# A change to a kernel

A Trainium2 kernel in raw Bass. Each change is traced through the code before it is run; then its result is given, and at the end why.

## The inputs

From the reference program:

~~~python
kernel_name = 'mk_vit_tower_cls_d2_tok_img768_r4_66144b'
~~~

The reference program's inputs, by name, type and shape:

~~~text
x: float32 [32, 3, 64, 64]
cls_tok: float32 [1, 1, 192]
L0_tok_W: float32 [192, 768]
L0_tok_b: float32 [192]
L0_attn_w_qkv: float32 [192, 576]
L0_attn_b_qkv: float32 [576]
L0_attn_w_l: float32 [12, 12]
L0_attn_b_l: float32 [12]
L0_attn_w_w: float32 [12, 12]
L0_attn_b_w: float32 [12]
L0_attn_w_proj: float32 [192, 192]
L0_attn_b_proj: float32 [192]
L0_ffn_norm_scale: float32 [192]
L0_ffn_gate_w: float32 [16, 192]
L0_ffn_gate_b: float32 [16]
L0_ffn_mlp1_w: float32 [16, 768, 192]
L0_ffn_mlp1_b: float32 [16, 768]
L0_ffn_mlp2_w: float32 [16, 192, 384]
L0_ffn_mlp2_b: float32 [16, 192]
L1_attn_Wb: float32 [192, 192]
L1_attn_bb: float32 [192]
L1_attn_Wd: float32 [192, 1]
L1_attn_bd: float32 [1]
L1_attn_Wi: float32 [192, 192]
L1_attn_bi: float32 [192]
L1_attn_gamma: float32 [192]
L1_attn_beta: float32 [192]
L1_ffn_router_w: float32 [192, 8]
L1_ffn_wi: float32 [8, 192, 768]
L1_ffn_wo: float32 [8, 768, 192]
~~~

## The kernel

This version passes the check below. Parts that the changes do not touch are left out, as marked.

~~~python
import math
from contextlib import ExitStack
import concourse.bass as bass
from concourse import mybir
F32 = mybir.dt.float32
F32R = mybir.dt.float32r
BF16 = mybir.dt.bfloat16
I32 = mybir.dt.int32
ALU = mybir.AluOpType
ACT = mybir.ActivationFunctionType
AX_X = mybir.AxisListType.X
IMAGES, PATCHES, DIM = 32, 16, 192
SEQ = PATCHES + 1
TOKENS = IMAGES * SEQ
IMG_TILE = 7
TILE = IMG_TILE * SEQ
NTILES = -(-IMAGES // IMG_TILE)
TILE_IMGS = [min(IMG_TILE, IMAGES - IMG_TILE * i) for i in range(NTILES)]
ROWS = [n * SEQ for n in TILE_IMGS]
HALF = TOKENS // 2
PAD_A = IMAGES // 2 - 2 * IMG_TILE
PAD_B = IMG_TILE - PAD_A
KA, KB = 128, DIM - 128
PIX = 768
PIXC = PIX // 128
# ... lines 26 to 29 left out
E0, F0, TOPK = 16, 384, 4
E1, F1 = 8, 768
# ... lines 32 to 34 left out
C0, C1 = F0 // 128, F1 // 128
W1C = 768
W2C0, W2C1 = C0 * DIM, C1 * DIM
# ... lines 38 to 53 left out
PK2, PK2_COLS = layout([
    ("scale", DIM), ("gb", E0), ("b1", E0 * 6), ("ball", 7), ("gamma", DIM), ("beta", DIM), ("sel", NBLK),
    ("wall_a", 7 * NBLK), ("gate_a", E0), ("rout_a", E1), ("wall_b", 7 * NBLK), ("gate_b", E0), ("rout_b", E1)])
COMB_HL, COMB_EXACT = 80, 96
COMB_ROWS = COMB_EXACT + E0
SPLIT2 = 2 * (7 * NBLK + E0 + E1)
RW, RW_COLS = layout([
    ("ones", 128), ("bv", DIM), ("bw", HEADS * SEQ), ("b2", DIM)])
def build(nc, xp, tokw, rows, pk1, pk2, w0, w1, out):
    ctx = ExitStack()
    with ctx:
# ... lines 65 to 86 left out
        gl = sb("gl", [128, NTILES, E0])
# ... lines 88 to 90 left out
        gexp = sb("gexp", [128, NTILES, E0])
        top8 = sb("top8", [128, NTILES, 8])
        tops = sb("tops", [128, NTILES, 8])
        rest = sb("rest", [128, NTILES, E0])
        same = [sb("same", [128, NTILES, E1])]
        count = sb("count", [128, NTILES])
        comb = sb("comb", [128, NTILES, E0])
# ... lines 98 to 116 left out
        b1x = sb("b1x", [128, E0 * 6])
        xs = sb("xs", [128, 2, TOKENS], F32R)
        xa_lo = sb("xa_lo", [128, TOKENS], F32R)
        xa_hi, xb_hl = xs[:, 0, :], xs[:, 1, :]
        p2_hl = sb("p2_hl", [128, 2, SPLIT2], F32R)
        p2_hi, p2_lo = p2_hl[:, 0, :], p2_hl[:, 1, :]
        raw1 = [sb(f"raw1_{k}", [128, 2 * W1C]) for k in range(2)]
        raw2 = [sb(f"raw2_{k}", [128, W2C1]) for k in range(2)]
        w1_hi = [sb(f"w1_hi{k}", [128, 2 * W1C], F32R) for k in range(2)]
        w1_lo = [sb(f"w1_lo{k}", [128, 2 * W1C], F32R) for k in range(2)]
# ... lines 127 to 173 left out
        hid_hi = [sb(f"hid_hi{k}", [128, C0, TOKENS], F32R, stack=late) for k in range(2)]
        hid_lo = [sb(f"hid_lo{k}", [128, C0, TOKENS], F32R, stack=late) for k in range(2)]
        w2_hi = [sb(f"w2_hi{k}", [128, 2 * W2C1], F32R, stack=late) for k in range(2)]
        lin = [sb("lin0", [128, C0, TOKENS], stack=late)]
        gact = [sb("gact0", [128, C0, TOKENS], stack=late)]
        comb_bc = sb("comb_bc", [128, E0, TOKENS], stack=late)
        comb_t = sb("comb_t", [E0, TOKENS], stack=late)
        comb_hl = sb("comb_hl", [COMB_HL, TOKENS], F32R, stack=late)
        lin.append(sb("lin1", [128, C0, TOKENS], stack=late))
        gact.append(sb("gact1", [128, C0, TOKENS], stack=late))
# ... lines 184 to 195 left out
        comb_dram = nc.dram_tensor("comb_dram", (E0, TOKENS), F32).ap()
        ps = ctx.enter_context(nc.psum_tensor("ps", [128, 8, 512], F32))
# ... lines 198 to 203 left out
        def p2_parts(name):
            (a, n), (b, _) = PK2[name + "_a"], PK2[name + "_b"]
            o = PK2["wall_a"][0]
            return [t[:, c - o:c - o + n] for t in (p2_hi, p2_lo) for c in (a, b)]
# ... lines 208 to 210 left out
        def tile_cols(i):
            return slice(TILE * i, TILE * i + ROWS[i])
# ... lines 213 to 217 left out
        tr = [dict(mm=sem(f"tr{k}_mm"), act=sem(f"tr{k}_act"), dve=sem(f"tr{k}_dve")) for k in range(5)]
# ... lines 219 to 225 left out
        wq_split, p2_split, v_out, qkv_in, bv_in = (sem(n) for n in ("wq_split", "p2_split", "v_out", "qkv_in", "bv_in"))
        wq_low = sem("wq_low")
        rt = [dict(mm=sem(f"rt{k}_mm"), shift=sem(f"rt{k}_shift"), exp=sem(f"rt{k}_exp")) for k in range(2)]
# ... lines 229 to 233 left out
        moe = [dict(raw1=[sem(f"m{k}_raw1_{j}") for j in range(2)], raw2=[sem(f"m{k}_raw2_{j}") for j in range(2)],
                    **{n: sem(f"m{k}_{n}") for n in names})
               for k, names in enumerate((
                   ("w1_hi", "w1_lo", "w2_hi", "w2_lo", "up", "gact", "lin", "scaled", "clamp", "aval", "hid_hi", "hid_lo", "down"),
                   ("w1_hi", "w1_lo", "w2_hi", "w2_lo", "up", "hid_hi", "hid_lo", "down", "y_act", "y_dve")))]
# ... lines 239 to 249 left out
        shift4, habs_ready = sem("shift4"), sem("habs_ready")
        stored = sem("stored")
        SORT_BANKS = ((0, 1, 2), (3, 4, 5))
        COUNT_BANK, PLACE_BANK = 3, 7
        UP_BANKS = (0, 1, 2, 6)
        Y_BANKS = ((4, 5), (3, 7))
        ROWS_IN = 16 * (2 + COMB_HL // E0)
        FINAL_BANKS = (0, 1, 2, 6, 3)
        ACC_BANKS = (0, 1, 2, 3)
# ... lines 259 to 264 stand in the diff
        MIXED_BANKS = (1, 2, 3, 4)
# ... lines 266 to 272 stand in the diff
        WQ_PARTS = (slice(0, DIM), slice(DIM, 2 * DIM), slice(2 * DIM, 3 * DIM))
        wq_raw = pk1_sb[:, QKV_AT].rearrange("p (c n) -> p c n", c=2)
        GATE_MAX = LIMIT / (1.0 + math.exp(-1.702 * LIMIT))
        LAYERS = [
            dict(E=E0, C=C0, W2=W2C0, dram=w0, s=moe[0]),
            dict(E=E1, C=C1, W2=W2C1, dram=w1, s=moe[1]),
        ]
        def periods(eng, n_experts, period, ahead=2):
            period(0, 0, 0, 0, True, True)
# ... lines 282 to 290 left out
        def _(sp):
# ... lines 292 to 294 left out
            for i in range(1, NTILES):
                cols = slice(PIXC * TILE * i, PIXC * (TILE * i + ROWS[i]))
                sp.dma_start(xp_sb[:, cols], xp[:, cols]).then_inc(xp_in[i], 16)
            sp.dma_start(pk1_sb[:, QKV_AT.start:QKV_TAIL.start], pk1[:, QKV_AT.start:QKV_TAIL.start]).then_inc(qkv_in, 16)
            for half in (slice(0, KB), slice(KB, 128)):
                sp.dma_start(pk1_sb[half, QKV_TAIL], pk1[0:KB, QKV_TAIL]).then_inc(qkv_in, 16)
# ... lines 301 to 303 left out
            for at in range(0, COMB_HL, E0):
                sp.dma_start(b2_raw[at:at + E0, :], rows[:, RW["b2"][0]:RW["b2"][0] + DIM]).then_inc(rows_in, 16)
# ... lines 306 to 308 left out
            for half in (slice(0, KB), slice(KB, 128)):
                sp.dma_start(pk2_sb[half, SPLIT2_TAIL], pk2[0:KB, SPLIT2_TAIL]).then_inc(pk2_in, 16)
# ... lines 311 to 317 left out
            for n, layer in enumerate(LAYERS):
                s = layer["s"]
                for k in range(2):
                    if n:
                        sp.wait_ge(LAYERS[0]["s"]["w1_hi"], 2 * (E0 - 1 + k))
                        sp.wait_ge(LAYERS[0]["s"]["w1_lo"], 2 * (E0 - 1 + k))
                    load1(layer, layer["dram"], k, k)
                    if n:
                        sp.wait_ge(LAYERS[0]["s"]["w2_hi"], E0 - 1 + k)
                        sp.wait_ge(LAYERS[0]["s"]["w2_lo"], 2 * (E0 - 1 + k))
                    load2(layer, layer["dram"], k, k)
                if n == 0:
                    with sp.Fori(0, E0 // 2 - 1) as i:
                        for k in range(2):
                            sp.wait_ge(s["w1_hi"], 4 * i + 2 * k + 2)
                            sp.wait_ge(s["w1_lo"], 4 * i + 2 * k + 2)
# ... lines 334 to 337 left out
            for b in range(2, BLOCKS):
# ... lines 339 to 342 left out
                sp.wait_ge(s["w1_hi"], 2 * b - 2)
                sp.wait_ge(s["w1_lo"], 2 * b - 2)
# ... lines 345 to 350 left out
        def _(act):
# ... lines 352 to 361 left out
            def high_turned(k, i):
                act.wait_ge(tr[k]["mm"], i + 1)
                act.activation(xs[:, :, tile_cols(i)], ps[:, TURN_BANKS[k][i], 0:256].rearrange("p (c t) -> p c t", c=2)
                               [:, :, 0:ROWS[i]], ACT.Copy).then_inc(tr[k]["act"], 1)
            def split_w1(layer, e, k, pair, reused):
                s = layer["s"]
                act.wait_ge(s["raw1"][k], 16 * pair + 16)
                if reused:
                    act.wait_ge(s["up"], 6 * e - 6)
                for a in (0, W1C):
                    act.activation(w1_hi[k][:, a:a + W1C], raw1[k][:, a:a + W1C], ACT.Copy).then_inc(s["w1_hi"], 1)
# ... lines 373 to 418 left out
            def attended_out(i):
                act.wait_ge(tr[1]["mm"], i + 1)
                act.activation(xt[:, :, tile_cols(i)], ps[:, ATTEND_BANKS[i], 0:256].rearrange("p (c t) -> p c t", c=2)
                               [:, :, 0:ROWS[i]], ACT.Copy).then_inc(tr[1]["act"], 1)
            act.wait_ge(pk2_in, 48)
            act.activation(p2_hi, pk2_sb[:, PK2["wall_a"][0]:PK2_COLS], ACT.Copy).then_inc(p2_split, 1)
# ... lines 425 to 474 left out
            for i, r in enumerate(ROWS):
                act.activation(xn[0:r, i, :], h[0:r, i, 0:DIM], ACT.Identity, scale=rstd[0:r, i:i + 1], bias=xn_off[0:r, i:i + 1])\
                   .then_inc(ln[1]["xn"], 1)
            def exps(k, E):
                act.wait_ge(rt[k]["shift"], 1)
                act.activation((comb if k else gexp)[:, :, 0:E], gexp[:, :, 0:E], ACT.Exp).then_inc(rt[k]["exp"], 1)
            def period0(p, k, pair, age, has_up, has_next):
                layer, s = LAYERS[0], moe[0]
                def gated(c):
                    act.wait_ge(s["up"], 6 * p + 2 * c + 1)
                    if age > 1:
                        act.wait_ge(s["aval"], C0 * p - 2 * C0 + c + 1)
                    act.activation(gact[k][:, c, :].rearrange("p (a b) -> p a b", a=2), ps[:, 4:6, 0:HALF],
                                   ACT.Gelu_apprx_sigmoid, bias=b1x[:, bass.ds(6 * p + c, 1)]).then_inc(s["gact"], 1)
                def linear(c, e, b):
                    act.wait_ge(s["up"], 6 * e + 2 * c + 2)
                    if age > 1:
                        act.wait_ge(s["hid_lo"], C0 * p - 2 * C0 + (c + 1 if c < 2 else 1))
                    act.activation(lin[b][:, c, :].rearrange("p (a b) -> p a b", a=2), ps[:, 6:8, 0:HALF],
                                   ACT.Identity, bias=b1x[:, bass.ds(6 * e + 3 + c, 1)]).then_inc(s["lin"], 1)
                def high(c, e, b, old):
                    act.wait_ge(s["aval"], C0 * e + c + 1)
                    if old:
                        act.wait_ge(s["down"], 6 * e - 6 + 2 * c + 2)
                    act.activation(hid_hi[0][:, c, :], lin[b][:, c, :], ACT.Copy).then_inc(s["hid_hi"], 1)
                def split_w1_half(a):
                    n = moe[0 if has_next else 1]
                    act.wait_ge(n["raw1"][1 - k], 16 * (pair + k) + 16 if has_next else 16)
                    act.wait_ge(s["up"], 6 * p)
                    act.activation(w1_hi[1 - k][:, a:a + W1C], raw1[1 - k][:, a:a + W1C], ACT.Copy).then_inc(n["w1_hi"], 1)
                def split_w2_whole():
                    act.wait_ge(s["raw2"][k], 16 * pair + 16)
                    if age > 1:
                        act.wait_ge(s["down"], 6 * p - 6)
                    act.activation(w2_hi[k][:, 0:2 * W2C0].rearrange("p (c d) -> p c d", c=C0)[:, :, 0:DIM],
                                   raw2[k][:, 0:W2C0].rearrange("p (c d) -> p c d", d=DIM), ACT.Copy).then_inc(s["w2_hi"], 1)
                if age == 0:
# ... lines 512 to 519 left out
                if age == 1:
# ... lines 521 to 549 left out
            exps(0, E0)
            periods(act, E0, period0, 1)
            for hh in range(2):
                act.wait_ge(moe[0]["down"], 6 * E0 - 1 + hh)
                act.activation(acc[:, 0, hh * HALF:(hh + 1) * HALF], ps[:, ACC_BANKS[hh], 0:HALF], ACT.Copy).then_inc(acc_ready, 1)
# ... lines 555 to 582 left out
            def wall_out(func, dst, n, half):
                bank, a = 2 * (n // 2) + half, 64 * (n % 2)
                act.wait_ge(wall_mm, bank // 2 + 1)
                return act.activation(dst, ps[a:a + 64, bank, 0:HALF], func, bias=p2("ball")[a:a + 64, n:n + 1])
# ... lines 587 to 600 left out
            for hh in range(2):
                wall_out(ACT.Sigmoid, dec[64 * hh:64 * hh + 64, :], 3, hh).then_inc(dec_ready, 1)
# ... lines 603 to 608 left out
            for hh in range(2):
                for c in range(2):
                    bank, a, o = 4 + hh, 64 * c, 64 * hh
                    act.wait_ge(wall_mm, bank // 2 + 1)
                    act.activation(rmat[o:o + 64, :, c, 3, :].rearrange("p t b -> p b t"),
                                   ps[a:a + 64, bank, 0:HALF].rearrange(halves, t=SEQ), ACT.Identity,
                                   bias=p2("ball")[a:a + 64, 4 + c:5 + c]).then_inc(inj_ready, 1)
            act.wait_ge(wall_mm, 4)
            for hh in range(2):
                act.activation(rmat[64 * hh:64 * hh + 64, :, 2, 3, :].rearrange("p t b -> p b t"),
                               ps[0:64, 6 + hh, 0:HALF].rearrange(halves, t=SEQ), ACT.Identity,
# ... lines 620 to 645 left out
            for i, r in enumerate(ROWS):
# ... lines 647 to 655 left out
            def split_w2_half(b, n):
                s, k, c = moe[1], b % 2, slice(3 * n, 3 * n + 3)
                act.wait_ge(s["raw2"][k], 16 * (b // 2) + 16)
                if b > 1:
                    act.wait_ge(s["down"], C1 * b - C1)
# ... lines 661 to 667 left out
            def relu(b, j):
                s, n = moe[1], C1 * b + j
                act.wait_ge(s["up"], n + 1)
                if b > 1 and j == 0:
                    act.wait_ge(s["down"], C1 * b - C1)
                act.activation(hid_hi[b % 2][:].rearrange("p c t -> p (c t)")[:, j * HALF:(j + 1) * HALF],
                               ps[:, UP_BANKS[n % 4], 0:HALF], ACT.Relu).then_inc(s["hid_hi"], 1)
            def split_w1_half(b, n):
                s, k, a = moe[1], b % 2, n * W1C
                act.wait_ge(s["raw1"][k], 16 * (b // 2) + 16)
                act.wait_ge(s["up"], C1 * b - C1)
                act.activation(w1_hi[k][:, a:a + W1C], raw1[k][:, a:a + W1C], ACT.Copy).then_inc(s["w1_hi"], 1)
            def y_out(b):
                s = moe[1]
                to = 0 if b == 0 else act.value_load(offs[0:1, b:b + 1], min_val=0, max_val=TOKENS)
                act.wait_ge(s["down"], C1 * b + C1)
                if b:
                    act.wait_ge(s["y_act"], b)
                act.activation(ysrt[:, 0, bass.ds(to, HALF)], ps[:, Y_BANKS[b % 2][0], 0:HALF], ACT.Copy).then_inc(s["y_act"], 1)
# ... lines 687 to 708 left out
        def _(pool):
# ... lines 710 to 733 left out
            pool.wait_ge(ln[0]["xn"], NTILES)
            for i, r in enumerate(ROWS):
                pool.tensor_tensor(h[0:r, i, 0:DIM], h[0:r, i, 0:DIM], p1("bp", r), ALU.add).then_inc(hb_ready, 1)
            pool.wait_ge(ct_ready, 8)
            pool.dma_start(comb_dram[:, :], comb_t[:]).then_inc(comb_out, 16)
            pool.wait_ge(comb_out, 16)
            for n, (a, b) in enumerate(((1, 2), (2, 4), (4, E0))):
                pool.dma_start(comb_bc[:, a:b, :], comb_dram[a:b, :].rearrange("e t -> (e t)").partition_broadcast(128)
# ... lines 742 to 747 stand in the diff
                pool.tensor_tensor(h[0:r, i, 0:DIM], h[0:r, i, 0:DIM], xn[0:r, i, :], ALU.add).then_inc(hx_ready, 1)
                pool.wait_ge(hx_ready, NTILES + 1 + i)
                pool.tensor_tensor(h[0:r, i, 0:DIM], h[0:r, i, 0:DIM], p2("beta", r), ALU.add).then_inc(base2_ready, 1)
            for chain in range(2):
                pool.wait_ge(scan_step[chain], 2 * SEQ - 2)
            pool.memset(xsrt[:, :, TOKENS:].bitcast(F32), 0.0).then_inc(cleared, 1)
            pool.wait_ge(row_ready, 2)
            for i, r in enumerate(ROWS):
# ... lines 756 to 762 left out
            for c, m in enumerate(SORTED):
# ... lines 764 to 767 left out
        def _(dve):
            own = [0]
            def mark(ins):
                own[0] += 1
                ins.then_inc(dve_step, 1)
            def then(ins):
                mark(ins)
# ... lines 775 to 786 left out
            def low_turned(k, i):
                r, bank, cols = ROWS[i], TURN_BANKS[k][i], tile_cols(i)
                dve.wait_ge(tr[k]["act"], i + 1)
                dve.tensor_tensor(xa_lo[:, cols], ps[:, bank, 0:r], xs[:, 0, cols].bitcast(F32), ALU.subtract)\
                   .then_inc(tr[k]["dve"], 1)
                dve.tensor_tensor(xs[KB:128, 1, cols], ps[0:KB, bank, 128:128 + r], xs[0:KB, 1, cols].bitcast(F32),
                                  ALU.subtract).then_inc(tr[k]["dve"], 1)
# ... lines 794 to 805 left out
                    low_turned(t, i)
            def router():
                s, E, top = rt[0], E0, TOPK
                g, x, c = gl[:], gexp[:], comb[:]
                over = [128, NTILES, E]
                def each(v):
                    return v.unsqueeze(2).to_broadcast(over)
                def normalize(v):
                    then(dve.tensor_reduce(gsum[:], v, AX_X, ALU.add))
# ... lines 815 to 821 stand in the diff
                    then(dve.tensor_tensor(g, g, p2("gb").unsqueeze(1).to_broadcast(over), ALU.add))
                    then(dve.tensor_reduce(gmax[:], g, AX_X, ALU.max))
                    dve.tensor_tensor(x, g, each(gmax[:]), ALU.subtract).then_inc(s["shift"], 1)
                def largest():
                    mark(dve.memset(top8[:, :, top:8], 3.0e38))
                    for i in range(NTILES):
                        mark(dve.max(tops[:, i, :], g[:, i, :]))
                    dve.wait_ge(dve_step, own[0])
                    then(dve.tensor_copy(top8[:, :, 0:top], tops[:, :, 0:top]))
                    for i in range(NTILES):
                        mark(dve.match_replace(rest[:, i, :], top8[:, i, :], g[:, i, :], -3.0e38))
                def weights():
                    dve.wait_ge(s["exp"], 1)
                    dve.wait_ge(dve_step, own[0])
                    then(dve.scalar_tensor_tensor(c, rest[:], -1.0e38, x, ALU.is_le, ALU.mult))
                    normalize(c)
                    exact = comb_parts[:, :, COMB_EXACT:COMB_ROWS].bitcast(F32)
                    then(dve.tensor_tensor(exact, c, each(grec[:]), ALU.mult))
                    mark(dve.tensor_copy(comb_parts[:, :, 0:E0], exact))
                    mark(dve.tensor_copy(comb_parts[:, :, 64:64 + E0], exact))
                    dve.wait_ge(dve_step, own[0])
# ... lines 843 to 849 stand in the diff
                r = ROWS[i]
                dve.wait_ge(tok_mm, i + 1)
                then(dve.tensor_tensor(h[0:r, i, 0:DIM], ps[0:r, i, 0:DIM], tokw_sb[0:r, PIXC, :], ALU.add))
            def low_wq(n):
                at = WQ_PARTS[n]
                dve.wait_ge(wq_split, n + 1)
                dve.tensor_tensor(wq_lo[:, :, at], wq_raw[:, :, at], wq_hi[:, :, at].bitcast(F32), ALU.subtract).then_inc(wq_low, 1)
            layer_norm(0, 0, h, embedded, lambda n: low_wq(n) if n < 2 else None)
# ... lines 858 to 878 left out
            def low_w1_first(e, n):
                s, a = moe[0], n * W1C
                dve.wait_ge(s["w1_hi"], 2 * e + n + 1)
                dve.tensor_tensor(w1_lo[e][:, a:a + W1C], raw1[e][:, a:a + W1C], w1_hi[e][:, a:a + W1C].bitcast(F32),
                                  ALU.subtract).then_inc(s["w1_lo"], 1)
# ... lines 884 to 928 left out
            dve.wait_ge(p2_split, 1)
            dve.tensor_tensor(p2_lo, pk2_sb[:, PK2["wall_a"][0]:PK2_COLS], p2_hi.bitcast(F32), ALU.subtract)\
               .then_inc(p2_split, 1)
# ... lines 932 to 964 left out
            dve.tensor_copy(b1v[:, :, 0:C0], p2b[:, :, 0:C0]).then_inc(b1_ready, 1)
            dve.tensor_scalar(b1v[:, :, C0:6], p2b[:, :, C0:6], 1.0, None, ALU.add).then_inc(b1_ready, 1)
# ... lines 967 to 978 left out
            def combine_out():
                dve.wait_ge(ct_mm, NTILES)
                for a, b, to in ((0, COMB_HL, comb_hl), (COMB_EXACT, COMB_ROWS, comb_t)):
                    dve.tensor_copy(to[:, 0:4 * TILE].rearrange("p (t c) -> p t c", t=4),
                                    ps[a:b, 0, :].rearrange("p (t c) -> p t c", t=4)[:, :, 0:TILE]).then_inc(ct_ready, 1)
                    dve.tensor_copy(to[:, 4 * TILE:TOKENS], ps[a:b, 1, 0:ROWS[4]]).then_inc(ct_ready, 1)
            def period0(p, k, pair, age, has_up, has_next):
                s = moe[0]
                def scaled(c, e, b, first=False):
                    dve.wait_ge(s["gact"], C0 * e + c + 1)
# ... lines 989 to 995 left out
                def clamp(c, e, b):
                    dve.wait_ge(s["lin"], C0 * e + c + 1)
                    dve.tensor_scalar(lin[b][:, c, :], lin[b][:, c, :], 1.0 + LIMIT, 1.0 - LIMIT, ALU.min, ALU.max)\
                       .then_inc(s["clamp"], 1)
                def value(c, e, b):
                    dve.wait_ge(s["scaled"], C0 * e + c + 1)
                    dve.wait_ge(s["clamp"], C0 * e + c + 1)
                    dve.tensor_tensor(lin[b][:, c, :], gact[b][:, c, :], lin[b][:, c, :], ALU.mult).then_inc(s["aval"], 1)
                def low(c, e, b, old):
                    dve.wait_ge(s["hid_hi"], C0 * e + c + 1)
                    if old:
                        dve.wait_ge(s["down"], 6 * e - 6 + 2 * c + 2)
                    dve.tensor_tensor(hid_lo[0][:, c, :], lin[b][:, c, :], hid_hi[0][:, c, :].bitcast(F32), ALU.subtract)\
                       .then_inc(s["hid_lo"], 1)
                def low_w1_half(n):
# ... lines 1011 to 1013 left out
                    dve.wait_ge(s["up"], 6 * p)
                    dve.wait_ge(s["w1_hi"], 2 * p + 2 + n + 1)
                    dve.tensor_tensor(w1_lo[1 - k][:, a:a + W1C], raw1[1 - k][:, a:a + W1C],
                                      w1_hi[1 - k][:, a:a + W1C].bitcast(F32), ALU.subtract).then_inc(s["w1_lo"], 1)
                def low_w2_whole(e, b):
                    parts = w2_hi[b][:, 0:2 * W2C0].rearrange("p (c d) -> p c d", c=C0)
# ... lines 1020 to 1025 left out
                if age == 0:
# ... lines 1027 to 1039 left out
                if age == 1:
                    dve.wait_ge(comb_in[0], 16)
                if age == 2:
# ... lines 1043 to 1054 left out
                low(2, p - 1, 1 - k, age > 1)
# ... lines 1056 to 1064 left out
            periods(dve, E0, period0, 1)
            for hh in range(2):
                dve.wait_ge(moe[0]["down"], 6 * E0 - 1 + hh)
                dve.tensor_copy(acc[:, 1, hh * HALF:(hh + 1) * HALF], ps[:, ACC_BANKS[2 + hh], 0:HALF]).then_inc(acc_tail, 1)
# ... lines 1069 to 1095 left out
            def low_w1_of(b, n):
                s, a = moe[1], n * W1C
                dve.wait_ge(s["w1_hi"], 2 * b + n + 1)
                dve.tensor_tensor(w1_lo[b][:, a:a + W1C], raw1[b][:, a:a + W1C], w1_hi[b][:, a:a + W1C].bitcast(F32),
                                  ALU.subtract).then_inc(s["w1_lo"], 1)
            low_w1_of(0, 0)
            low_w1_of(0, 1)
            mark(dve.memset(hs[:, 0:PAD_A], 0.0))
            mark(dve.memset(hs[:, PAD_A + IMAGES // 2:], 0.0))
            def bvec_out(c):
                bank, a = 2 * (c // 2) + 1, 64 * (c % 2)
                dve.wait_ge(wall_mm, bank // 2 + 1)
                dve.tensor_scalar(bvec[64:128, c, :], ps[a:a + 64, bank, 0:HALF], p2("ball")[a:a + 64, c:c + 1], None, ALU.add)\
                   .then_inc(nsq_ready, 1)
            def crossed(n, c, d, sign):
                mark(dve.scalar_tensor_tensor(cross[:, n, :], bvec[:, c, :], sign, bvec[:, d, :], ALU.mult, ALU.mult))
# ... lines 1112 to 1118 left out
            mark(dve.tensor_tensor(nsq[:], bsq[:, 2, :], bsq[:, 1, :], ALU.add))
# ... lines 1120 to 1137 left out
            mark(dve.scalar_tensor_tensor(f_sq[:], sinc[:], 0.5, g_of[:], ALU.mult, ALU.mult))
            then(dve.scalar_tensor_tensor(cos_a[:], sin_h[:], -2.0, sin_h[:], ALU.mult, ALU.mult))
            mark(dve.scalar_tensor_tensor(cos_a[:], cos_a[:], 1.0, dec[:], ALU.add, ALU.mult))
# ... lines 1141 to 1143 left out
            mark(dve.tensor_tensor(fcross[:], cross[:], f_sq[:].unsqueeze(1).to_broadcast(by), ALU.mult))
# ... lines 1145 to 1217 left out
            for i, r in enumerate(ROWS):
                dve.wait_ge(cat_hi, i + 1)
                for to, of in ((slice(DIM, DIM + KB), slice(KA, DIM)), (slice(DIM + KB, 2 * DIM), slice(0, KA))):
                    dve.tensor_tensor(xcat[0:r, i, to], xn[0:r, i, of], xcat[0:r, i, of].bitcast(F32), ALU.subtract)\
# ... lines 1222 to 1225 left out
            dve.wait_ge(rt[1]["mm"], NTILES)
            bank = ps[:, 6, 0:NTILES * 2 * E1].rearrange("p (t a e) -> p t a e", a=2, e=E1)
            mark(dve.tensor_reduce(gl[0:TILE, 0:4, 0:E1], bank[0:TILE, 0:4].rearrange("p t a e -> p t e a"), AX_X, ALU.add))
            then(dve.tensor_reduce(gl[0:ROWS[4], 4:5, 0:E1], bank[0:ROWS[4], 4:5].rearrange("p t a e -> p t e a"), AX_X, ALU.add))
            then(dve.tensor_reduce(gmax[:], g, AX_X, ALU.max))
            dve.tensor_tensor(x, g, gmax[:].unsqueeze(2).to_broadcast(each), ALU.subtract).then_inc(rt[1]["shift"], 1)
            dve.wait_ge(rt[1]["shift"], 1)
# ... lines 1233 to 1242 left out
            for half in range(2):
                for i, r in enumerate(ROWS):
                    cols = slice(half * HALF, (half + 1) * HALF)
                    dve.tensor_scalar(pick[0:r, i, cols], at_row[0:r, cols], place[0:r, i:i + 1], None, ALU.is_equal)\
# ... lines 1247 to 1253 left out
            def low_w2_half(b, n):
                s, k, c = moe[1], b % 2, slice(3 * n, 3 * n + 3)
# ... lines 1256 to 1267 left out
            def overflow():
                dve.wait_ge(offs_ready, 2)
                more, by, to, which = (over[:, n, :] for n in range(4))
# ... lines 1271 to 1273 left out
                then(dve.scalar_tensor_tensor(to, more, float(HALF), by, ALU.is_gt, ALU.mult))
                then(dve.scalar_tensor_tensor(which, more, float(HALF), at_row[0:1, 0:E1], ALU.is_gt, ALU.mult))
                then(dve.tensor_reduce(more[:, 0:1], to, AX_X, ALU.add))
# ... lines 1277 to 1279 left out
            def probability():
                dve.wait_ge(rt[1]["exp"], 1)
                then(dve.tensor_reduce(gsum[:], comb[:, :, 0:E1], AX_X, ALU.add))
                dve.reciprocal(h[:, :, DIM], gsum[:]).then_inc(row_ready, 1)
            def low(b, j):
                s, n, k = moe[1], C1 * b + j, b % 2
                cols = slice(j * HALF, (j + 1) * HALF)
                dve.wait_ge(s["hid_hi"], n + 1)
                if b > 1 and j == 0:
                    dve.wait_ge(s["down"], C1 * b - C1)
                dve.scalar_tensor_tensor(hid_lo[k][:].rearrange("p c t -> p (c t)")[:, cols], ps[:, UP_BANKS[n % 4], 0:HALF], 0.0,
                                         hid_hi[k][:].rearrange("p c t -> p (c t)")[:, cols].bitcast(F32), ALU.max, ALU.subtract)\
                   .then_inc(s["hid_lo"], 1)
            def y_out(b):
                s = moe[1]
                to = 0 if b == 0 else dve.value_load(offs[0:1, b:b + 1], min_val=0, max_val=TOKENS)
                dve.wait_ge(s["down"], C1 * b + C1)
                if b:
                    dve.wait_ge(s["y_dve"], b)
                dve.tensor_copy(ysrt[:, 1, bass.ds(to, HALF)], ps[:, Y_BANKS[b % 2][1], 0:HALF]).then_inc(s["y_dve"], 1)
            def low_w1_half(b, n):
                s, k, a = moe[1], b % 2, n * W1C
                dve.wait_ge(s["up"], C1 * b - C1)
                dve.wait_ge(s["w1_hi"], 2 * b + n + 1)
                dve.tensor_tensor(w1_lo[k][:, a:a + W1C], raw1[k][:, a:a + W1C], w1_hi[k][:, a:a + W1C].bitcast(F32),
                                  ALU.subtract).then_inc(s["w1_lo"], 1)
# ... lines 1306 to 1331 left out
            for c, m in enumerate(SORTED):
# ... lines 1333 to 1336 left out
        def _(pe):
            def turned(k, src, i):
                r, b = ROWS[i], TURN_BANKS[k][i]
                pe.transpose(ps[:, b, 0:r], src[0:r, i, 0:128], ident[0:r, 0:r])
                pe.transpose(ps[0:KB, b, 128:128 + r], src[0:r, i, 128:DIM], ident[0:r, 0:r]).then_inc(tr[k]["mm"], 1)
# ... lines 1342 to 1344 left out
            def x_split(k):
                pe.wait_ge(tr[k]["act"], NTILES)
                pe.wait_ge(tr[k]["dve"], 2 * NTILES)
            def group(dst, pairs):
                for n, (a, b) in enumerate(pairs):
                    ins = pe.matmul(dst, a, b, start=(n == 0), stop=(n == len(pairs) - 1), skip_group_check=True)
                return ins
            def embed(i):
# ... lines 1353 to 1357 left out
                for c in range(PIXC):
                    if i == 0 and c == EMBED_FIRST:
                        pe.wait_ge(xp_in[0], 32)
                    ins = pe.matmul(ps[0:r, i, 0:DIM], xp_sb[:, a + c * r:a + (c + 1) * r], tokw_sb[:, c, :], start=(c == 0),
                                    stop=(c == PIXC - 1), skip_group_check=True)
# ... lines 1363 to 1375 left out
            def products(hi_a, hi_b, lo_a, lo_b):
                return [(hi_a, xa_hi), (hi_b, xb_hl), (hi_a, xa_lo), (lo_a, xa_hi), (lo_b, xb_hl)]
            def by_halves(dsts, parts):
                for n, (w, x) in enumerate(parts):
                    for hh in range(2):
                        ins = pe.matmul(dsts[hh], w, x[:, hh * HALF:(hh + 1) * HALF], start=(n == 0), stop=(n == len(parts) - 1),
                                        skip_group_check=True)
                return ins
            def query_key(n, hh):
                w0_ = (n % 2) * DIM + (n // 2) * HD
                w = slice(w0_, w0_ + HD)
                return group(ps[0:HD, 2 * n + hh, 0:HALF], [(p, x[:, hh * HALF:(hh + 1) * HALF]) for p, x in products(
                    wq_hi[:, 0, w], wq_hi[:, 1, w], wq_lo[:, 0, w], wq_lo[:, 1, w])])
            pe.wait_ge(tr[0]["act"], 3)
            pe.wait_ge(tr[0]["dve"], 6)
# ... lines 1391 to 1393 left out
            x_split(0)
# ... lines 1395 to 1400 left out
            def value_part(j):
                i, n = j // 5, j % 5
                r, w = ROWS[i], slice(2 * DIM, 3 * DIM)
# ... lines 1404 to 1407 left out
                ins = pe.matmul(ps[0:r, VALUE_BANKS[i], 0:DIM], x[:, tile_cols(i)], v, start=(n == 0), stop=(n == 4),
                                skip_group_check=True)
                if n == 4:
                    ins.then_inc(v_mm, 1)
            def score(n, b):
# ... lines 1413 to 1419 left out
                ins = pe.matmul(ps[0:HROWS, SCORE_BANKS[n], b * SEQ:(b + 1) * SEQ], qd[0:HD, hf, img, :],
                                k_sb[0:HD, hf, img * SEQ:(img + 1) * SEQ], start=True, stop=True, skip_group_check=True)
                if b == IMAGES // 2 - 1:
                    ins.then_inc(sc_mm, 1)
            def mix_part(n, j):
                gh, ih = QUARTERS[n] // 2, QUARTERS[n] % 2
                hf, cols = j % 2, slice(HALF // 2 * (j // 2), HALF // 2 * (j // 2 + 1))
# ... lines 1427 to 1430 left out
                ins = pe.matmul(ps[0:HROWS, MIXED_BANKS[n], cols], lmix[0:HROWS, hf, gh * HG:(gh + 1) * HG].rearrange("p g n -> p (g n)"),
                                sco[0:HROWS, 2 * hf + ih, cols], start=(hf == 0), stop=(hf == 1), skip_group_check=True)
# ... lines 1433 to 1453 left out
            def mix(i):
# ... lines 1455 to 1457 left out
                for hf, K in ((0, HROWS + 1), (1, HROWS)):
                    both = prob[0:K, 2 * hf:2 * hf + 2, :].rearrange("p a b -> p (a b)")
                    pairs.append((both[:, tile_cols(i)], wmix[0:K, hf].rearrange("p g n -> p (g n)")))
                group(ps[0:r, HEADS_BANKS[i], 0:HEADS * SEQ], pairs).then_inc(mix_mm, 1)
            def attend(i):
# ... lines 1463 to 1467 left out
                for q in range(HEADS // 2):
                    at, c = 32 * (q % 4), 128 * (q // 4)
                    ins = group(ps[at:at + 32, ATTEND_BANKS[i], c:c + r],
                                [(v_pad[0:r, i, g, :], abd[i][0:r, g, 0:r]) for g in (2 * q, 2 * q + 1)])
                ins.then_inc(tr[1]["mm"], 1)
            def project(i):
                r = ROWS[i]
                pe.wait_ge(tr[1]["act"], i + 1)
                group(ps[0:r, PROJ_BANKS[i], 0:DIM], [
                    (xt[0:KA, 0, tile_cols(i)], p1("wp_a")),
                    (xt[0:KB, 1, tile_cols(i)], p1("wp_b", KB))]).then_inc(proj_mm, 1)
            def rms_turned(i):
                pe.wait_ge(t_ready, i + 1)
                turned(2, xw, i)
# ... lines 1482 to 1489 left out
            attend(0)
            mix(3)
            mix(4)
            attend(1)
            project(0)
            attend(2)
            project(1)
            attend(3)
# ... lines 1498 to 1526 stand in the diff
                by_halves([ps[:, 4 + 2 * (j % 2) + hh, 0:HALF] for hh in range(2)], w1_products(w1_hi[k], w1_lo[k], col))\
                    .then_inc(s["up"], 1)
            def down0(e, k, j, last):
                s, c, hh = moe[0], j // 2, j % 2
                cols = slice(hh * HALF, (hh + 1) * HALF)
                w = w2_hi[k][:, c * 2 * DIM:(c + 1) * 2 * DIM]
                main, tail, low = w[:, 0:128], w[:, 128:256], w[:, 256:384]
                end = last and c == C0 - 1
                hi, lo = hid_hi[0][:, c, cols], hid_lo[0][:, c, cols]
                pe.wait_ge(s["w2_hi"], e + 1)
                pe.wait_ge(s["hid_hi"], C0 * e + c + 1)
                pe.matmul(ps[:, ACC_BANKS[hh], 0:HALF], main, hi, start=False, stop=False, skip_group_check=True)
                pe.wait_ge(s["w2_lo"], 2 * e + 2)
                pe.matmul(ps[:, ACC_BANKS[hh], 0:HALF], low, hi, start=False, stop=False, skip_group_check=True)
                pe.matmul(ps[:, ACC_BANKS[2 + hh], 0:HALF], tail, hi, start=False, stop=False, skip_group_check=True)
                pe.wait_ge(s["hid_lo"], C0 * e + c + 1)
                pe.matmul(ps[:, ACC_BANKS[hh], 0:HALF], main, lo, start=False, stop=end, skip_group_check=True)
                pe.matmul(ps[:, ACC_BANKS[2 + hh], 0:HALF], tail, lo, start=False, stop=end, skip_group_check=True)\
                  .then_inc(s["down"], 1)
            def combine_rows():
                pe.wait_ge(comb_ready, 1)
                for i, r in enumerate(ROWS):
                    b, c = (0, 128 * i) if i < 4 else (1, 0)
                    pe.transpose(ps[0:COMB_ROWS, b, c:c + r], comb_parts[0:r, i, :].bitcast(F32), ident[0:r, 0:r]).then_inc(ct_mm, 1)
            def broadcast_first():
                pe.wait_ge(ct_ready, 6)
                for hh in range(2):
                    ins = pe.matmul(ps[:, 2 + hh, 0:HALF], first_hl[:], comb_hl[:, hh * HALF:(hh + 1) * HALF], start=True,
                                    stop=True, skip_group_check=True)
                ins.then_inc(bc_mm, 1)
            def bias_sums(n):
                for hh in range(2):
                    pe.matmul(ps[:, ACC_BANKS[2 * n + hh], 0:HALF], b2_hl[:, 128 * n:128 * n + 128],
                              comb_hl[:, hh * HALF:(hh + 1) * HALF], start=True, stop=False, skip_group_check=True)
            def period0(p, k, pair, age, has_up, has_next):
                s = moe[0]
                if has_up:
                    pe.wait_ge(s["w1_hi"], 2 * p + 2)
                    pe.wait_ge(s["w1_lo"], 2 * p + 2)
                for j in range(6):
                    if has_up:
                        up0(p, k, j, age)
                    if age > 1:
                        down0(p - 1, 1 - k, j, not has_up)
                    if age == 0 and j == 4:
                        combine_rows()
                    if age == 1 and j == 0:
                        broadcast_first()
                if age == 1:
                    pe.wait_ge(ct_ready, 8)
                    bias_sums(0)
                    pe.wait_ge(s["scaled"], C0)
# ... lines 1579 to 1584 stand in the diff
                pe.matmul(ps[0:r, OUT_BANKS[i], 0:DIM], ident[0:r, 0:r], h[0:r, i, 0:DIM], start=True, stop=False,
                          skip_group_check=True)
            def summed_turned(i):
                at = ps[0:ROWS[i], OUT_BANKS[i], :]
                pe.wait_ge(acc_ready, 1 if i < 2 else 2)
                pe.wait_ge(acc_tail, 1 if i < 2 else 2)
                pe.matmul(at[:, 0:KA], acc[:, 0, tile_cols(i)], ident[:], start=False, stop=False, skip_group_check=True)
                pe.matmul(at[:, KA:DIM], acc[:, 1, tile_cols(i)], p2("sel"), start=False, stop=True, skip_group_check=True)\
                  .then_inc(ot_mm, 1)
# ... lines 1594 to 1597 left out
            pe.wait_ge(moe[0]["gact"], C0 * E0)
            pe.wait_ge(moe[0]["lin"], C0 * E0)
# ... lines 1600 to 1614 left out
            x_split(3)
            hi_a, hi_b, lo_a, lo_b = p2_parts("wall")
            for n in range(4):
                w = slice(2 * n * NBLK, min(2 * n + 2, 7) * NBLK)
                dsts = [ps[0:128, 2 * n + hh, 0:HALF] if n < 3 else ps[0:64, 6 + hh, 0:HALF] for hh in range(2)]
# ... lines 1620 to 1625 left out
            def states_turned(i):
                r, a, b = ROWS[i], tile_cols(i).start, tile_cols(i).stop
                for c in range(3):
                    to = ps[0:r, i, c:DIM:3]
                    if b <= HALF:
                        ins = pe.transpose(to, of_token[0:64, at0 + a:at0 + b, c], ident[0:64, 0:64])
                    elif a >= HALF:
                        ins = pe.transpose(to, of_token[64:128, at0 + a - HALF:at0 + b - HALF, c], ident[64:128, 64:128])
                    else:
                        ins = pe.matmul(to, of_token[0:64, at0 + a:at0 + b, c], ident[0:64, 0:64], start=(c == 0), stop=False,
                                        skip_group_check=True)
                if a < HALF < b:
                    ins.then_inc(ht_first, 1)
                    pe.wait_ge(ht_first, 1)
                    for c in range(3):
                        ins = pe.matmul(ps[0:r, i, c:DIM:3], of_token[64:128, at0 + a - HALF:at0 + b - HALF, c],
                                        ident[64:128, 64:128], start=False, stop=(c == 2), skip_group_check=True)
                ins.then_inc(ht_mm, 1)
            states_turned(0)
            states_turned(1)
            states_turned(2)
            norm_turned(4, 4, 0)
            states_turned(3)
            norm_turned(4, 4, 1)
            states_turned(4)
# ... lines 1651 to 1657 stand in the diff
            pe.matmul(ps[0:slots, COUNT_BANK, 0:128], flat, all_ones[0:TILE, :], start=True, stop=True, skip_group_check=True)\
              .then_inc(count_mm, 1)
            pe.matmul(ps[0:128, PLACE_BANK, 0:slots], later[0:TILE, :], flat, start=True, stop=False, skip_group_check=True)
            pe.wait_ge(count_out, 1)
            pe.matmul(ps[0:128, PLACE_BANK, 0:slots], counts[:], later[0:slots, 0:slots], start=False, stop=True,
                      skip_group_check=True).then_inc(place_mm, 1)
            def sort(half):
                for i, r in enumerate(ROWS):
# ... lines 1666 to 1668 left out
                    for c in range(3):
                        ins = pe.matmul(ps[:, SORT_BANKS[half][c], 0:HALF], xcat[0:r, i, 128 * c:128 * c + 128],
                                        pick[0:r, i, half * HALF:(half + 1) * HALF], start=(i == 0), stop=(i == NTILES - 1),
                                        skip_group_check=True)
# ... lines 1673 to 1675 left out
            def up1(b, j, at):
                s, n, k = moe[1], C1 * b + j, b % 2
                x = [xsrt[:, c, at] for c in range(3)]
                hi, lo = w1_hi[k], w1_lo[k]
                pa, pb = slice(j * 128, j * 128 + 128), slice(W1C + j * 128, W1C + j * 128 + 128)
                if n >= 4:
                    pe.wait_ge(s["hid_lo"], n - 3)
                group(ps[:, UP_BANKS[n % 4], 0:HALF], [(hi[:, pa], x[0]), (hi[:, pb], x[1]), (hi[:, pa], x[2]), (lo[:, pa], x[0]),
                                                       (lo[:, pb], x[1])]).then_inc(s["up"], 1)
            def down1(b, c):
                s, k = moe[1], b % 2
# ... lines 1687 to 1697 left out
                pe.matmul(main_at, main, hi, start=begin, stop=False, skip_group_check=True)
                pe.matmul(main_at, low, hi, start=False, stop=False, skip_group_check=True)
                pe.matmul(tail_at, tail, hi, start=begin, stop=False, skip_group_check=True)
                pe.wait_ge(s["hid_lo"], C1 * b + c + 1)
                pe.matmul(main_at, main, lo, start=False, stop=end, skip_group_check=True)
                pe.matmul(tail_at, tail, lo, start=False, stop=end, skip_group_check=True).then_inc(s["down"], 1)
# ... lines 1704 to 1706 left out
            window = slice(0, HALF)
            for p in range(BLOCKS + 1):
# ... lines 1709 to 1711 left out
                if p < BLOCKS:
                    pe.wait_ge(moe[1]["w1_hi"], 2 * p + 2)
                    pe.wait_ge(moe[1]["w1_lo"], 2 * p + 2)
                for j in range(C1):
# ... lines 1716 to 1719 left out
                    if j == 3 and p < BLOCKS - 1:
                        pe.wait_ge(offs_ready, 3 if p == BLOCKS - 2 else 2)
                        to = pe.value_load(offs[0:1, p + 1:p + 2], min_val=0, max_val=TOKENS)
                window = bass.ds(to, HALF)
            pe.wait_ge(moe[1]["y_act"], BLOCKS)
            pe.wait_ge(moe[1]["y_dve"], BLOCKS)
            for c, m in enumerate(SORTED):
                cols = slice(128 * c, 128 * c + m)
                pe.transpose(ps[0:m, FINAL_BANKS[c], 0:128], ysrt[:, 0, cols], ident[:])
                pe.matmul(ps[0:m, FINAL_BANKS[c], 128:DIM], ysrt[:, 1, cols], p2("sel"), start=True, stop=True, skip_group_check=True)\
                  .then_inc(ot_mm, 1)
def lay_out(a):
    import numpy as np
    def ab(w):
        second = np.zeros((128, w.shape[1]), w.dtype)
        second[0:KB] = w[KA:DIM]
# ... lines 1736 to 1738 left out
    def pack(where, cols, parts, n=128):
        out = np.zeros((n, cols), np.float32)
# ... lines 1741 to 1745 left out
    cols = np.zeros((PIX, IMAGES, SEQ), x.dtype)
    cols[:, :, 1:] = x
    cols = cols.reshape(PIXC, 128, TOKENS).transpose(1, 0, 2)
    xp = np.concatenate([cols[:, :, TILE * i:TILE * i + r].reshape(128, PIXC * r) for i, r in enumerate(ROWS)], axis=1)
# ... lines 1750 to 1778 left out
    b1 = a["L0_ffn_mlp1_b"].reshape(E0, F0, 2).transpose(0, 2, 1).reshape(E0 * 6, 128).T
    pk2 = pack(PK2, PK2_COLS, {
        "scale": every_row(a["L0_ffn_norm_scale"]), "gamma": every_row(a["L1_attn_gamma"]), "beta": every_row(a["L1_attn_beta"]),
        "gate_a": gate_a, "gate_b": gate_b, "gb": np.broadcast_to(a["L0_ffn_gate_b"], (128, E0)), "b1": b1,
# ... lines 1783 to 1785 left out
    def expert_blocks(first, second):
        E, C = first.shape[0], second.shape[1] // 128
        tail = first[:, KA:DIM]
        second = second.reshape(E, C, 128, DIM).transpose(0, 2, 1, 3).reshape(E, 128, C * DIM)
        return np.concatenate([first[:, 0:KA], np.concatenate([tail, tail], axis=1), second], axis=2)
    m1 = a["L0_ffn_mlp1_w"].reshape(E0, F0, 2, DIM).transpose(0, 3, 2, 1).reshape(E0, DIM, 2 * F0)
# ... lines 1792 to 1808 left out
~~~

## The check

Each version is built for the chip and then run in the instruction-level simulator with its race detector on. The run must end, and the outputs must be finite and agree with the reference within bounds. A version can fail by a data race, a semaphore race, a deadlock, NaN or inf, wrong values, a read of memory that it has not written, or a refusal by the build. The simulator fills memory that was never written with NaN and refuses most reads of bytes that still belong to an earlier tile.

## Change 1, to the kernel above

~~~diff
--- before.py
+++ after.py
@@ -259,6 +259,7 @@
         OUT_BANKS = (4, 5, 6, 7, 0)
         QUARTERS = (0, 2, 1, 3)
         CLEARED = 14
+        GATE_BANK = 0
         EMBED_FIRST = 3
         SCORE_BANKS = (0, 6, 7, 0)
         VALUE_BANKS = (1, 2, 3, 4, 5)
@@ -266,7 +267,7 @@
         HEADS_BANKS = (5, 6, 7, 3, 4)
         ATTEND_BANKS = (0, 1, 2, 3, 4)
         PROJ_BANKS = (5, 6, 7, 0, 1)
-        TURN_BANKS = {0: (0, 1, 2, 3, 4), 2: (2, 3, 4, 5, 6), 3: (1, 2, 3, 4, 5), 4: (5, 6, 7, 0, 1)}
+        TURN_BANKS = {0: (0, 1, 2, 3, 4), 2: (2, 3, 4, 5, 7), 3: (1, 2, 3, 4, 5), 4: (5, 6, 7, 0, 1)}
         QKV_AT = slice(PK1["wqkv_a"][0], PK1["wqkv_b"][0] + 3 * DIM)
         QKV_TAIL = slice(PK1["wqkv_b"][0], QKV_AT.stop)
         SPLIT2_TAIL = slice(PK2["wall_b"][0], PK2_COLS)
@@ -742,6 +743,7 @@
                                .rearrange("p (e t) -> p e t", t=TOKENS)).then_inc(comb_in[n], 16)
             pool.wait_ge(ln[1]["xn"], NTILES)
             for i, r in enumerate(ROWS):
+                pool.wait_ge(moe[0]["down"], 6 * (2 * i + 3))
                 pool.tensor_tensor(h[0:r, i, 0:DIM], h[0:r, i, 0:DIM], xn[0:r, i, :], ALU.add).then_inc(hx_ready, 1)
             pool.wait_ge(ln[2]["xn"], 2 * NTILES)
             for i, r in enumerate(ROWS):
@@ -815,7 +817,7 @@
                     then(dve.reciprocal(grec[:], gsum[:]))
                 def logits():
                     dve.wait_ge(s["mm"], NTILES)
-                    bank = ps[:, 3, 0:NTILES * 2 * E].rearrange("p (t a e) -> p t a e", a=2, e=E)
+                    bank = ps[:, GATE_BANK, 0:NTILES * 2 * E].rearrange("p (t a e) -> p t a e", a=2, e=E)
                     for tiles, m in ((slice(0, 4), TILE), (slice(4, 5), ROWS[4])):
                         mark(dve.tensor_reduce(gl[0:m, tiles, :], bank[0:m, tiles].rearrange("p t a e -> p t e a"), AX_X, ALU.add))
                     dve.wait_ge(dve_step, own[0])
@@ -843,7 +845,7 @@
                     dve.tensor_tensor(comb_parts[:, :, 32:32 + E0], exact, comb_parts[:, :, 0:E0].bitcast(F32), ALU.subtract)\
                        .then_inc(comb_ready, 1)
                 return logits, largest, weights
-            mark(dve.memset(ps[KB:128, 0:7, 128:256], 0.0))
+            mark(dve.memset(ps[KB:128, 0:8, 128:256], 0.0))
             dve.memset(prob[96:128], 1.0).then_inc(cleared, 1)
             dve.wait_ge(cleared, CLEARED)
             def embedded(i):
@@ -1498,29 +1500,36 @@
             project(2)
             attend(4)
             project(3)
-            rms_turned(0)
-            project(4)
-            for i in range(1, NTILES):
-                rms_turned(i)
-            x_split(2)
-            pe.wait_ge(p2_split, 2)
-            def route(name, n, bank, done):
+            def gate(i):
+                pe.wait_ge(tr[2]["act"], i + 1)
+                pe.wait_ge(tr[2]["dve"], 2 * i + 2)
+                if i == 0:
+                    pe.wait_ge(p2_split, 2)
+                route("gate", E0, GATE_BANK, rt[0]["mm"], i)
+            def route(name, n, bank, done, i):
                 at_a, at_b = (PK2[name + part][0] - PK2["wall_a"][0] for part in ("_a", "_b"))
                 both_a, both_b = (p2_hl[:, :, a:a + n] for a in (at_a, at_b))
-                for i, r in enumerate(ROWS):
-                    to, cols = ps[0:r, bank, 2 * n * i:2 * n * i + 2 * n], tile_cols(i)
-                    pe.matmul(to.rearrange("p (a n) -> p a n", a=2), xa_hi[:, cols], both_a, start=True, stop=False,
-                              skip_group_check=True)
-                    pe.matmul(to.rearrange("p (a n) -> p a n", a=2), xb_hl[:, cols], both_b, start=False, stop=False,
-                              skip_group_check=True)
-                    pe.matmul(to[:, 0:n], xa_lo[:, cols], p2_hi[:, at_a:at_a + n], start=False, stop=True, skip_group_check=True)\
-                      .then_inc(done, 1)
-            route("gate", E0, 3, rt[0]["mm"])
+                r = ROWS[i]
+                to, cols = ps[0:r, bank, 2 * n * i:2 * n * i + 2 * n], tile_cols(i)
+                pe.matmul(to.rearrange("p (a n) -> p a n", a=2), xa_hi[:, cols], both_a, start=True, stop=False,
+                          skip_group_check=True)
+                pe.matmul(to.rearrange("p (a n) -> p a n", a=2), xb_hl[:, cols], both_b, start=False, stop=False,
+                          skip_group_check=True)
+                pe.matmul(to[:, 0:n], xa_lo[:, cols], p2_hi[:, at_a:at_a + n], start=False, stop=True, skip_group_check=True)\
+                  .then_inc(done, 1)
             def w1_products(hi, lo, col):
                 a, b = slice(col, col + 128), slice(W1C + col, W1C + col + 128)
                 return products(hi[:, a], hi[:, b], lo[:, a], lo[:, b])
+            def open_half(j, hh):
+                col = (j // 2 + C0 * (j % 2)) * 128
+                cols = slice(hh * HALF, (hh + 1) * HALF)
+                return group(ps[:, 4 + 2 * (j % 2) + hh, 0:HALF],
+                             [(w, x[:, cols]) for w, x in w1_products(w1_hi[0], w1_lo[0], col)])
             def up0(p, k, j, age):
                 s = moe[0]
+                if age == 0 and j < 2:
+                    open_half(j, 1).then_inc(s["up"], 1)
+                    return
                 if age or j > 1:
                     pe.wait_ge(s["lin" if j % 2 else "gact"], C0 * p + j // 2)
                 col = (j // 2 + C0 * (j % 2)) * 128
@@ -1579,6 +1588,21 @@
                     bias_sums(1)
                     for j in range(6):
                         down0(p - 1, 1 - k, j, False)
+            rms_turned(0)
+            project(4)
+            rms_turned(1)
+            rms_turned(2)
+            rms_turned(3)
+            gate(0)
+            rms_turned(4)
+            gate(1)
+            gate(2)
+            pe.wait_ge(moe[0]["w1_hi"], 2)
+            pe.wait_ge(moe[0]["w1_lo"], 2)
+            open_half(0, 0)
+            open_half(1, 0)
+            gate(3)
+            gate(4)
             periods(pe, E0, period0, 1)
             def residual(i):
                 r = ROWS[i]
@@ -1651,7 +1675,8 @@
             for i in range(2, NTILES):
                 norm_turned(4, 4, i)
             x_split(4)
-            route("rout", E1, 6, rt[1]["mm"])
+            for i in range(NTILES):
+                route("rout", E1, 6, rt[1]["mm"], i)
             slots = E1 * NTILES
             flat = hot[0:TILE].rearrange("p e t -> p (e t)")
             pe.wait_ge(hot_ready, 1)
~~~

### Trace

1. The diff, hunk by hunk.
 - A new constant `GATE_BANK = 0`.
 - `TURN_BANKS[2]` moves its last tile from bank 6 to bank 7.
 - Pool: `pool.wait_ge(moe[0]["down"], 6 * (2 * i + 3))` before each `h += xn`.
 - DVE `logits` reads `ps[:, GATE_BANK, 0:160]`, where it read bank 3.
 - The DVE zero memset covers banks 0:8, where it covered 0:7 (partitions 64:128, columns 128:256).
 - PE: the block of turns and `route` leaves its place. `route` takes one tile, and `gate(i)` waits on `tr[2]` and `p2_split`. `open_half` is new, and `up0` returns early for `age == 0 and j < 2`.
 - PE: a new sequence before `periods` interleaves turns, gates and two open halves.
 - PE: the second router loops over `route("rout", E1, 6, ..., i)`.

2. Bank 7 for turn 2, tile 4. ROWS = 119, 119, 119, 119, 68. `rms_turned(4)` writes bank 7, columns 0:68 and 128:196. Is the earlier tenant drained? `PROJ_BANKS[2]` is 7, so `project(2)` wrote columns 0:192 there. `rms_turned(4)` waits `t_ready` 5, after tiles 0 to 4 have been normalized, and tile 2's normalization consumes its projection. The old bank 6 stood in the same relation to `project(1)`.

3. `high_turned` reads all 128 partitions of columns 128:196 in bank 7, while the transpose fills only partitions 0:64 there. Who writes partitions 64:128? The widened memset zeroes them. `project(2)` may then replace columns 128:192; those values are finite, and 192:196 stay zero unless a later writer reaches them. The rows land in `xs[64:128, 1, cols]`, and `low_turned` overwrites them with the low part, so their values never reach a product. The extension supplies the needed first write.

4. Does the wider memset collide at startup? Embedding uses banks 0 to 4. The first printed PE use of bank 7 is `query_key(3, 1)`, bank 2*3+1 = 7, behind `tr[0]` waits that DVE raises after its first layer norm, later on the same queue than the memset. The operand is fp32 on VectorE, legal in PSUM.

5. Gate bank 0. `gate(i)` writes partitions 0:r, columns 32i:32i+32, so tile 4 ends at column 160, matching `NTILES * 2 * E`. The last earlier tenants are `attend(0)` and `project(3)` (`PROJ_BANKS[3]` = 0). `project(3)` needs DVE to have read it; `rms_turned(3)` stands before `gate(0)` and waits `t_ready` 4, tile 3's normalization. The tensor engine also starts matmuls in program order, per the Trainium skill's TensorE page, so the gate follows that wait. After that `combine_rows` writes banks 0 and 1 behind `comb_ready`, which DVE raises after `logits` has read bank 0. Closed in both directions.

6. Accumulation in bank 0. The skill's PSUM page says a `first_mm` write clears bits over the bank in its quadrants, and harms only a group still open. Each `route` call issues start, accumulate, accumulate before another gate starts, and `open_half` uses other banks. `gate(1)` therefore clears bits of finished sums only and leaves their data.

7. Gate waits. For i = 0: act 1, dve 2; i = 2: act 3, dve 6; i = 4: act 5, dve 10. `low_turned` increments twice per tile and `high_turned` once, so the counts name exactly tile i. The last equals the old `x_split(2)`. `p2_split` at 2 is taken once at i = 0 and covers both later gates and the router. `rt[0]["mm"]` still reaches 5.

8. Open halves. HALF = 272. `open_half(0, 0)` reads `xs` and `xa_lo` columns 0:272; tiles 0 to 2 cover 0:357, all awaited by `gate(2)`. Its banks: j=0 gives 4, j=1 gives 4+2 = 6. Bank 4 held turn tile 2, drained by `gate(2)`'s act 3 and dve 6. Bank 6 held `project(1)`, drained before `t_ready` 2, and turn 2 no longer uses it. Had tile 4 remained in bank 6, `rms_turned(4)` could still have been being read there; the move to 7 removes that.

9. Second halves. `open_half(j, 1)` reads columns 272:544 after `gate(4)`, and writes banks 5 and 7. Those held turn tiles 3 and 4, drained by `gate(3)` and `gate(4)`. `up` is incremented once per j, so `gated(0)` at up 1 reads banks 4:6 with both halves complete in PE order, and `linear(0)` at up 2 reads 6:8. For j=2, the old wait on `gact` ≥ 1 still guards bank reuse.

10. Weights. `col` for j=0 is 0 and for j=1 is 384, the same expression as in `up0`; `w1_hi[0]` belongs to expert 0. The new waits `w1_hi` 2 and `w1_lo` 2 equal period 0's `2 * p + 2`, so both halves of the split are complete. The `group` order is the same five products with one start and one stop.

11. Could those waits deadlock? PE now needs `w1_lo` 2 before `gate(3)`, and DVE's `logits` needs five gates. The cycle would exist only if DVE ran `low_w1_first(0, n)` after `logits`. Its calls lie in left-out lines; the definition precedes the `p2_lo` write and the router. Likewise `gate(0)` waits `p2_split` 2 before `rms_turned(4)`; a cycle would arise if `p2_lo` were issued after `low_turned(2, 4)` on DVE, or `p2_hi` after `high_turned(2, 4)` on ACT. ACT writes `p2_hi` right after defining `attended_out`, and the printed `p2_lo` matches that early place. The printed lines show no cycle; this cannot be closed fully.

12. Pool. Thresholds are 18, 30, 42, 54, 66. `down` gains six per expert, reaching 96, so all are met. Does a period need Pool afterwards? The `comb_in` DMAs are issued before this loop, `residual` reads `h` after `periods` on PE, and `beta` waits `ln[2]`. No printed MoE line waits `hx_ready` or reads `h`. `down` has one incrementing engine, and the thresholds are plain lower bounds.

13. Names and the second router. `gate` refers to `route`, defined after it but before the first call. `route("rout", E1, 6, ..., i)` emits the same fifteen matmuls in tile order, after `x_split(4)`. No SBUF is added.

14. Weighing. Banks, column ranges and counts agree at each moved access. The riskiest new access is `open_half(1, 0)` into bank 6 before the last gates, closed by tile 4's move to bank 7 and by `t_ready`. What remains is the left-out DVE order of step 11, where a deadlock is possible but nothing printed supports it. The forecast is a pass.

Verdict before the run: it passes the check (chance of passing: 82 in 100).

### Result

The version passed the check.

## Why change 1 passed

A near version failed with a data race:

~~~text
PsumBankConflict: PSUM bank conflict (core 0): PE WRITE(ps) and the earlier Activation READ(ps) both use PSUM bank 3, partitions 0-31, and nothing orders them: the earlier instruction is Activation instruction #73 and engine PE is only synchronized with Activation instructions through #72.
Prior Instruction I-325 : ACT Activation wait:S[tr2_mm]>=2 out=[dt.float32r@xs_set+119:[[1088, 128], [544, 2], [1, 119]]] in=[dt.float32@ps_set+1536:[[4096, 128], [128, 2], [1, 119]], 0, 1, 0] func=ActivationFunctionType.Copy  update:S[tr2_act]++1
[cut]
~~~

From that version to this one:

~~~diff
--- before.py
+++ after.py
@@ -260,4 +260,5 @@
         QUARTERS = (0, 2, 1, 3)
         CLEARED = 14
+        GATE_BANK = 0
         EMBED_FIRST = 3
         SCORE_BANKS = (0, 6, 7, 0)
@@ -817,5 +818,5 @@
                 def logits():
                     dve.wait_ge(s["mm"], NTILES)
-                    bank = ps[:, 3, 0:NTILES * 2 * E].rearrange("p (t a e) -> p t a e", a=2, e=E)
+                    bank = ps[:, GATE_BANK, 0:NTILES * 2 * E].rearrange("p (t a e) -> p t a e", a=2, e=E)
                     for tiles, m in ((slice(0, 4), TILE), (slice(4, 5), ROWS[4])):
                         mark(dve.tensor_reduce(gl[0:m, tiles, :], bank[0:m, tiles].rearrange("p t a e -> p t e a"), AX_X, ALU.add))
@@ -845,5 +846,5 @@
                        .then_inc(comb_ready, 1)
                 return logits, largest, weights
-            mark(dve.memset(ps[KB:128, 0:7, 128:256], 0.0))
+            mark(dve.memset(ps[KB:128, 0:8, 128:256], 0.0))
             dve.memset(prob[96:128], 1.0).then_inc(cleared, 1)
             dve.wait_ge(cleared, CLEARED)
@@ -1505,5 +1506,5 @@
                 if i == 0:
                     pe.wait_ge(p2_split, 2)
-                route("gate", E0, 3, rt[0]["mm"], i)
+                route("gate", E0, GATE_BANK, rt[0]["mm"], i)
             def route(name, n, bank, done, i):
                 at_a, at_b = (PK2[name + part][0] - PK2["wall_a"][0] for part in ("_a", "_b"))
~~~

The place most easily broken is the bank of the early gate. `gate(0)` is now issued after `rms_turned(3)` and, of the turn's counts, waits only `tr[2]["act"]` 1 and `tr[2]["dve"]` 2, which is tile 0. Copies of tiles 1 to 3 out of `TURN_BANKS[2] = (2, 3, 4, 5, 7)` may still be running. `GATE_BANK = 0` is in none of those banks, so no gate meets a turn still being read.

The near version had `route("gate", E0, 3, rt[0]["mm"], i)`. Its message names an Activation read that waits `tr2_mm` >= 2, with output offset 119 (tile 1) and input offset 1536 = 3 * 512, bank 3. PE was synchronized with Activation only through #72, and the reader is #73. The PE write is not printed; it is likely the first matmul of `gate(0)`. The old code also put the gate in bank 3, but `x_split(2)` protected it by waiting for all five tiles. The other differing line, the memset widened to banks 0:8, has no part in this message; it is the first write of bank 7 that step 3 describes.

The deciding rule comes from the message and agrees with the Trainium skill's PSUM page: two engines using one bank and quadrant must be ordered, whatever the columns. Bank 0's earlier tenant, `project(3)`, lies behind `t_ready`, whose raising lines are left out. Afterwards, `combine_rows` waits `comb_ready`, raised after `logits` has read bank 0.

On a chip. No chip run of this version is shown, and a pass in the simulator leaves that open.

The trace in hindsight. The forecast was right. Step 5 decided it, naming bank 0's tenants before and after the gates, though it never said that bank 3 would meet turn tile 1. Recounted: gate columns end at 5 * 32 = 160; Pool thresholds are 18, 30, 42, 54, 66 of 96; tiles 0 to 2 cover 357 columns against 272 needed; the open halves use banks 4 and 6, then 5 and 7. Steps 2, 5 and 8 rested on `t_ready`, raised in left-out lines, and step 11 left the order of `low_w1_first` and `p2_lo` on DVE open. Its "only if" is too narrow: PE also waits `w1_hi` 2, so ACT's first `split_w1`, whose call is left out, must stand before `exps(0, E0)`. The passing run settles that deadlock doubt in the simulator.

To carry over. When a whole-phase wait is split into per-tile waits so that work starts early, check that the early write's PSUM bank is not one that later tiles of the same phase still occupy on another engine, even at other columns.
